# A change to a kernel

A Trainium2 kernel in raw Bass. Each change is traced through the code before it is run; then its result is given, and at the end why.

## The inputs

From the reference program:

~~~python
kernel_name = 'mk_dlrm_tower_d1_rec_r8_d5c9ba'
~~~

The reference program's inputs, by name, type and shape:

~~~text
dense_ctx: float32 [512, 16]
ids: int32 [512, 40]
tbl_0: float32 [1250, 32]
tbl_1: float32 [1250, 32]
tbl_2: float32 [12500, 32]
tbl_3: float32 [12500, 32]
tbl_4: float32 [1250, 32]
tbl_5: float32 [1000, 32]
tbl_6: float32 [12500, 32]
tbl_7: float32 [125000, 32]
tbl_8: float32 [1250, 32]
tbl_9: float32 [125000, 32]
tbl_10: float32 [1000, 32]
tbl_11: float32 [1000, 32]
tbl_12: float32 [1000, 32]
tbl_13: float32 [1000, 32]
tbl_14: float32 [12500, 32]
tbl_15: float32 [1000, 32]
tbl_16: float32 [125000, 32]
tbl_17: float32 [12500, 32]
tbl_18: float32 [12500, 32]
tbl_19: float32 [1000, 32]
tbl_20: float32 [125000, 32]
tbl_21: float32 [1250, 32]
tbl_22: float32 [125000, 32]
tbl_23: float32 [1000, 32]
tbl_24: float32 [1250, 32]
tbl_25: float32 [12500, 32]
tbl_26: float32 [1000, 32]
tbl_27: float32 [1250, 32]
tbl_28: float32 [125000, 32]
tbl_29: float32 [12500, 32]
tbl_30: float32 [12500, 32]
tbl_31: float32 [1250, 32]
tbl_32: float32 [1000, 32]
tbl_33: float32 [1250, 32]
tbl_34: float32 [1250, 32]
tbl_35: float32 [12500, 32]
tbl_36: float32 [1000, 32]
tbl_37: float32 [1250, 32]
tbl_38: float32 [12500, 32]
tbl_39: float32 [1000, 32]
W_top1: float32 [796, 512]
b_top1: float32 [512]
W_top2: float32 [512, 256]
b_top2: float32 [256]
W_top3: float32 [256, 1]
L0_rec_bilinear_matrices: float32 [780, 32, 32]
~~~

## The kernel

This version passes the check below.

~~~python
from contextlib import ExitStack
import numpy as np
import concourse.bass as bass
from concourse import mybir
F32 = mybir.dt.float32
I32 = mybir.dt.int32
F16 = mybir.dt.float16
BF16 = mybir.dt.bfloat16
ALU = mybir.AluOpType
ACT = mybir.ActivationFunctionType
P = 128
D = 32
FB = P // D
B = 512
BT = B // P
F = 40
NK = F // FB
F_PAIRS = F * (F - 1) // 2
DENSE = 16
N1, N2 = 512, 256
Y_TILES = FB
YB = B // Y_TILES
M1, M2 = N1 // P, N2 // P
ROWS = [1250, 1250, 12500, 12500, 1250, 1000, 12500, 125000, 1250, 125000, 1000, 1000, 1000, 1000, 12500, 1000, 125000,
        12500, 12500, 1000, 125000, 1250, 125000, 1000, 1250, 12500, 1000, 1250, 125000, 12500, 12500, 1250, 1000, 1250,
        1250, 12500, 1000, 1250, 12500, 1000]
OH_BLOCKS = (0, 1, 2, 3)
OH_ROWS = (1000, 1000, 1000, 1250)
OH_P = 125
OH_CHUNKS = [n // OH_P for n in OH_ROWS]
OH_FIRST = [sum(OH_CHUNKS[:j]) for j in range(len(OH_BLOCKS) + 1)]
OH_FIELDS = []
for _n in OH_ROWS:
    OH_FIELDS += [f for f in range(F) if ROWS[f] == _n and f not in OH_FIELDS][:FB]
OTHER_FIELDS = [f for f in range(F) if f not in OH_FIELDS]
SPLIT_AT = {(0, 4): 1, (1, 4): 2, (2, 4): 3}
ORDER = []
for _k in range(F // FB):
    _from = OH_FIELDS if _k in OH_BLOCKS else OTHER_FIELDS
    _n = len([f for f in ORDER if f in _from])
    ORDER += _from[_n:_n + FB]
assert sorted(ORDER) == list(range(F))
OWN_PAIRS = [[(3, 0), (3, 1), (3, 2)], [(0, 1), (1, 2), (2, 0)]]
OWN_ZERO = [(3, 3), (1, 3)]
assert sorted(tuple(sorted(p)) for p in sum(OWN_PAIRS, [])) == [(a, b) for a in range(FB) for b in range(a + 1, FB)]
def tile_plan():
    tiles = []
    for k in range(NK):
        tiles += [(k, None, k), (k, None, k)]
        tiles += [(k, s, i) for i in range(k) for s in range(FB)]
    return tiles
TILES = tile_plan()
NT = len(TILES)
NG = NT // 2
assert NT % 2 == 0
NBURST = -(-NT // FB)
BPC = D // FB
NC = -(-NBURST // BPC)
SHORT = NBURST - (NC - 1) * BPC
FIRST_SLOT = [k * (k - 1) // 2 + 2 * k for k in range(NK + 1)]
def chunk_of(m):
    return (0, m) if m < SHORT else (1 + (m - SHORT) // BPC, (m - SHORT) % BPC)
def ends_chunk(m):
    return m == NBURST - 1 or chunk_of(m)[0] != chunk_of(m + 1)[0]
def fields_of(t):
    k, s, i = TILES[t]
    if i == k:
        return [(u, ORDER[FB * k + s], ORDER[FB * k + u]) for s, u in OWN_PAIRS[t % 2]]
    return [(u, ORDER[FB * k + s], ORDER[FB * i + u]) for u in range(FB)]
assert (sorted(tuple(sorted(p[1:])) for t in range(NT) for p in fields_of(t))
        == [(a, b) for a in range(F) for b in range(a + 1, F)])
E_RING, PROD_RING, HOT_RING, RAW_RING = 4, 6, 4, 2
XT_AFTER = {3: 5, 4: 5, 5: 7, 6: 9, 7: 11, 8: 13, 9: 15}
HOT_BEFORE = {("transpose", 0): [(0, 8)], ("group", 0): [(1, 2)], ("transpose", 1): [(1, 6)], ("group", 1): [(2, 2)],
              ("group", 2): [(2, 2)], ("transpose", 2): [(2, 4)], ("group", 4): [(3, 3)], ("group", 5): [(3, 3)],
              ("group", 7): [(3, 3)], ("transpose", 3): [(3, 1)]}
EARLY = [((0, 1, 2), (40, 44, 50, 54)), ((3, 4), (72, 78, 84, 88))]
LATE = [(5, 0), (5, 1), (5, 2), (5, 3), (6, 0), (6, 1), (6, 2), (6, 3)]
W1_SPLIT = 3
W1_LOADS = {7: (0, W1_SPLIT), 8: (W1_SPLIT, NC)}
MLP_AT = 7
MLP_LOADS = 2 * 16
EARLY_MM = [(M1 * e + m, m, c, c == chunks[0], c == chunks[-1])
            for e, (chunks, _) in enumerate(EARLY) for m in range(M1) for c in chunks]
def step_plan():
    units = []
    for k in range(NK):
        g = k * k
        units.append((k, [g]))
        units += [(k, [g + 1 + 2 * i, g + 2 + 2 * i]) for i in range(k)]
    early_at = [at for chunks, ats in EARLY for at in ats for _ in chunks]
    steps = [("transpose", 0), ("group", 0), ("transpose", 1), ("group", 1), ("group", 2), ("group", 3), ("transpose", 2)]
    bursts = 0
    early = 0
    for k, groups in units[3:]:
        steps += [("group", g) for g in groups]
        g = groups[-1]
        while 2 * bursts + 1 <= g - 3:
            steps.append(("burst", bursts))
            bursts += 1
        transpose_next = g >= k * k + XT_AFTER.get(k + 1, NG) - 1 and ("transpose", k + 1) not in steps
        while early < len(early_at) and early_at[early] <= g:
            steps.append(("layer 1", early))
            early += 1
        if transpose_next and k + 1 < NK:
            steps.append(("transpose", k + 1))
    steps += [("burst", m) for m in range(bursts, NBURST)]
    steps += [("layer 1 late", n) for n in range(len(LATE))]
    with_hot = []
    chunks = [0] * len(OH_BLOCKS)
    for step in steps:
        for j, n in HOT_BEFORE.get(step, []):
            with_hot += [("hot", (j, c)) for c in range(chunks[j], chunks[j] + n)]
            chunks[j] += n
        with_hot.append(step)
    for j, k in enumerate(OH_BLOCKS):
        at = with_hot.index(("hot", (j, OH_CHUNKS[j] - 1)))
        assert at < with_hot.index(("transpose", k)) and (k == 0 or at > with_hot.index(("transpose", k - 1)))
    assert [k for what, k in with_hot if what == "transpose"] == list(range(NK))
    assert [j for what, j in with_hot if what == "layer 1"] == list(range(len(EARLY_MM)))
    return with_hot
STEPS = step_plan()
HOTS = [k for what, k in STEPS if what == "hot"]
assert sorted(HOTS) == [(j, c) for j in range(len(OH_BLOCKS)) for c in range(OH_CHUNKS[j])]
def is_last_hot(h):
    return h[1] == OH_CHUNKS[h[0]] - 1
def slot_free(n):
    if n < HOT_RING:
        return None, 0
    h = HOTS[n - HOT_RING]
    return ("block", OH_BLOCKS[h[0]]) if is_last_hot(h) else ("used", len([i for i in HOTS[:n - HOT_RING + 1]
                                                                             if not is_last_hot(i)]))
def t_pairs():
    begin = next(g for what, g in STEPS[STEPS.index(("transpose", OH_BLOCKS[2])):] if what == "group")
    pair, before, last_in = [], [], {}
    ring = [0, 1]
    for g in range(NG):
        if g == begin:
            ring.append(2)
        pair.append(ring.pop(0))
        ring.append(pair[-1])
        before.append(last_in.get(pair[-1]))
        last_in[pair[-1]] = g
    return pair, before
PAIR, PAIR_BEFORE = t_pairs()
assert sorted(PAIR[-3:]) == [0, 1, 2]
BANK_OF = {OH_BLOCKS[1]: "ps_z", OH_BLOCKS[2]: "ps_t"}
def shared_bank_waits():
    waits = {}
    blocks = units = 0
    user = None
    for step in STEPS:
        what, k = step
        if what == "transpose" and k not in BANK_OF or what == "hot" and OH_BLOCKS[k[0]] not in BANK_OF:
            b = k if what == "transpose" else OH_BLOCKS[k[0]]
            if user != b:
                assert user is None
                waits[step] = (blocks, units)
                user = b
            if what == "transpose":
                blocks, user = b + 1, None
        elif what == "layer 1":
            unit, _, _, first, last = EARLY_MM[k]
            if first:
                assert user is None
                waits[step] = (blocks, units)
            user = None if last else "layer 1"
            units = unit + 1
    return waits
SHARED_BANK_WAITS = shared_bank_waits()
FREE = FB * SHORT
assert NT == FB * NBURST and FREE + DENSE <= D
def z_row(t, target):
    c, v = chunk_of(t // FB)
    return P * c + D * (t % FB) + FB * v + target
def dlrm_tower(nc, ids, ids_oh_rows, small_tables, tables, w_pairs, dense_t, w1, w2, vectors, out):
    ctx = ExitStack()
    with ctx:
        def sb(name, shape, dt=F32):
            return ctx.enter_context(nc.sbuf_tensor(name, shape, dt))
        def sem(name):
            return ctx.enter_context(nc.semaphore(name))
        idx = sb("idx", [P, BT * F], I32)
        emb = sb("emb", [P, E_RING, BT, P])
        tbl_oh = sb("tbl_oh", [P, OH_FIRST[-1] * FB * D])
        ramp = sb("ramp", [P, OH_FIRST[-1]])
        warm = sb("warm", [P, OH_FIRST[-1]])
        late_w = sb("late_w", [P, max(NC * N1 + M1 * N2, OH_FIRST[-1] * FB * D)])
        late_z = sb("late_z", [P, max(NC + M1, RAW_RING * FB) * B])
        tbl_rest = late_w[:, 0:OH_FIRST[-1] * FB * D]
        tbl_last = sb("tbl_last", [P, OH_FIRST[-1] * FB * D], BF16)
        w1_sb = late_w[:, 0:NC * N1].rearrange("p (c n) -> p c n", c=NC)
        w2_sb = late_w[:, NC * N1:NC * N1 + M1 * N2].rearrange("p (c n) -> p c n", c=M1)
        ids_raw = late_z[:, 0:RAW_RING * FB * B].bitcast(I32).rearrange("p (k f b) -> p k f b", f=FB, b=B)
        ids_oh = sb("ids16", [P, len(OH_BLOCKS), FB, B], F16)
        zt = late_z[:, 0:NC * B].rearrange("p (c b) -> p c b", c=NC)
        h1_more = tbl_oh[:, 0:M1 * B].rearrange("p (m b) -> p m b", m=M1)
        h1_part = late_z[:, NC * B:(NC + M1) * B].rearrange("p (m b) -> p m b", m=M1)
        xt = sb("xt", [P, NK, B])
        hot = sb("hot", [P, HOT_RING, FB, B], BF16)
        w_sb = sb("w_sb", [P, FIRST_SLOT[NK] * P])
        prod = sb("prod", [P, PROD_RING, 2 * B])
        ones = sb("ones", [P, BPC * D])
        ident = sb("ident", [P, P])
        vec_sb = sb("vec_sb", [P, M2 + M1 + M2])
        w3_sb, b1_sb, b2_sb = vec_sb[:, 0:M2], vec_sb[:, M2:M2 + M1], vec_sb[:, M2 + M1:]
        h1 = prod[:, 0:2, :].rearrange("p r (h b) -> p (r h) b", b=B)
        h2 = prod[:, 2, :].rearrange("p (h b) -> p h b", b=B)
        y_sb = prod[:, 3, 0:YB]
        ps_t = [ctx.enter_context(nc.psum_tensor(f"ps_t{n}", [P, 2 * B], F32)) for n in range(3)]
        ps_z = ctx.enter_context(nc.psum_tensor("ps_z", [P, B], F32))
        ps_x = ctx.enter_context(nc.psum_tensor("ps_x", [P, B], F32))
        ps_block = {k: ps_z[:, :] if bank == "ps_z" else ps_t[2][:, 0:B] for k, bank in BANK_OF.items()}
        ps_late = [ps_x[:, :], ps_t[PAIR[NG - 3]][:, 0:B], ps_t[PAIR[NG - 3]][:, B:2 * B], ps_t[PAIR[NG - 2]][:, 0:B]]
        ps_h2 = [ps_t[PAIR[NG - 1]][:, m * B:(m + 1) * B] for m in range(M2)]
        ids_in = sem("ids_in")
        gathered = [sem(f"gathered{k}") for k in range(NK)]
        w_in = [sem(f"w_in{k}") for k in range(NK)]
        mlp_in = sem("mlp_in")
        w1_in = {chunks: sem(f"w1_in{chunks[0]}") for chunks in W1_LOADS.values()}
        ident_zero, ident_made = sem("ident_zero"), sem("ident_made")
        ones_zero, ones_made = sem("ones_zero"), sem("ones_made")
        ramp_made = sem("ramp_made")
        ids_raw_in = [[sem(f"ids_raw_in{j}_{half}") for half in range(2)] for j in range(len(OH_BLOCKS))]
        ids_oh_made = sem("ids_oh_made")
        tbl_in = [sem(f"tbl_in{j}") for j in range(len(OH_BLOCKS))]
        tbl_rest_made, tbl_last_made = sem("tbl_rest_made"), sem("tbl_last_made")
        hot_made, hot_used = sem("hot_made"), sem("hot_used")
        dense_in = sem("dense_in")
        h1_early, h1_kept = sem("h1_early"), sem("h1_kept")
        h1_joined = sem("h1_joined")
        h1_added = sem("h1_added")
        transposed = sem("transposed")
        moved = sem("moved")
        t_made = sem("t_made")
        multiplied = sem("multiplied")
        summed = sem("summed")
        z_moved = sem("z_moved")
        h1_made, h1_act = sem("h1_made"), sem("h1_act")
        h2_made, h2_act, h2_dve = sem("h2_made"), sem("h2_act"), sem("h2_dve")
        y_made, y_moved, y_out = sem("y_made"), sem("y_moved"), sem("y_out")
        block = ctx.enter_context(nc.Block())
        def upper_halves(words):
            return words.bitcast(BF16).rearrange("p (n half) -> p n half", half=2)[:, :, 1]
        def tbl_cols(j):
            return slice(OH_FIRST[j] * FB * D, OH_FIRST[j + 1] * FB * D)
        def hot_rows(j):
            return slice(OH_FIRST[j], OH_FIRST[j + 1])
        @block.sync
        def _(sp):
            def load_weights(k):
                cols = slice(FIRST_SLOT[k] * P, FIRST_SLOT[k + 1] * P)
                sp.dma_start(w_sb[:, cols], w_pairs[:, cols]).then_inc(w_in[k], 16)
            def load_small_tables(j):
                sp.dma_start(tbl_oh[:, tbl_cols(j)], small_tables[:, tbl_cols(j)]).then_inc(tbl_in[j], 16)
            def load_small_ids(j):
                if j >= RAW_RING:
                    sp.wait_ge(ids_oh_made, 2 * (j - RAW_RING + 1))
                for half in range(2):
                    sp.dma_start(ids_raw[:, j % RAW_RING, 2 * half:2 * half + 2, :].rearrange("p f b -> p (f b)"),
                                 ids_oh_rows[j, half * 2 * B:(half + 1) * 2 * B].partition_broadcast(P)
                                 ).then_inc(ids_raw_in[j][half], 16)
            sp.dma_start(idx[:, :], ids).then_inc(ids_in, 16)
            load_small_tables(0)
            load_small_ids(0)
            load_small_ids(1)
            load_small_tables(1)
            load_weights(0)
            load_small_ids(2)
            load_small_tables(2)
            load_small_ids(3)
            load_small_tables(3)
            for k in range(1, 4):
                load_weights(k)
            for k in range(4, NK):
                sp.wait_ge(transposed, k - 2)
                load_weights(k)
                if k == MLP_AT:
                    sp.dma_start(w2_sb, w2.rearrange("(c p) n -> p c n", p=P)).then_inc(mlp_in, 16)
                    sp.wait_ge(z_moved, 1)
                    sp.dma_start(zt[FREE:FREE + DENSE, 0, :], dense_t).then_inc(dense_in, 16)
                    sp.dma_start(vec_sb[:, :], vectors).then_inc(mlp_in, 16)
                if k in W1_LOADS:
                    c0, c1 = W1_LOADS[k]
                    sp.dma_start(w1_sb[:, c0:c1, :],
                                 w1[c0 * P:c1 * P, :].rearrange("(c p) n -> p c n", p=P)).then_inc(w1_in[c0, c1], 16)
            sp.wait_ge(y_moved, 1)
            sp.dma_start(out.rearrange("(q b) o -> q (o b)", q=Y_TILES), y_sb[0::D, :]).then_inc(y_out, 16)
            sp.wait_ge(y_out, 16)
        looked_up = [k for k in range(NK) if k not in OH_BLOCKS]
        @block.gpsimd
        def _(pool):
            nc.gpsimd.memset(ident[:, :], 0.0).then_inc(ident_zero, 1)
            pool.wait_ge(ident_zero, 1)
            nc.gpsimd.affine_select(out=ident[:, :], in_=ident[:, :], compare_op=ALU.not_equal, fill=1.0,
                                    base=0, pattern=[[-1, P]], channel_multiplier=1).then_inc(ident_made, 1)
            for j in range(len(OH_BLOCKS)):
                nc.gpsimd.iota(ramp[:, hot_rows(j)], pattern=[[1, OH_CHUNKS[j]]], base=0,
                               channel_multiplier=OH_CHUNKS[j], allow_small_or_imprecise_dtypes=True).then_inc(ramp_made, 1)
            pool.wait_ge(ids_in, 16)
            for n, k in enumerate(looked_up):
                if n >= E_RING:
                    pool.wait_ge(transposed, looked_up[n - E_RING] + 1)
                for u in range(FB):
                    field = ORDER[FB * k + u]
                    for t in range(BT):
                        at = t * F + field
                        nc.gpsimd.indirect_dma_start(
                            emb[:, n % E_RING, t, u * D:(u + 1) * D], None, tables[field],
                            bass.IndirectOffsetOnAxis(ap=idx[:, at:at + 1], axis=0)).then_inc(gathered[k], 16)
            for m in range(M1):
                pool.wait_ge(h1_kept, M1 * (len(EARLY) - 1) + m + 1)
                nc.gpsimd.tensor_tensor(h1_part[:, m, :], h1_part[:, m, :], h1_more[:, m, :],
                                        ALU.add).then_inc(h1_joined, 1)
        GATHERED = FB * BT * 16
        @block.scalar
        def _(act):
            act.wait_ge(ramp_made, len(OH_BLOCKS))
            nc.scalar.activation(warm[:, :], ramp[:, :], ACT.Copy)
            for j in range(len(OH_BLOCKS)):
                for half in range(2):
                    act.wait_ge(ids_raw_in[j][half], 16)
                    nc.scalar.activation(ids_oh[:, j, 2 * half:2 * half + 2, :],
                                         ids_raw[:, j % RAW_RING, 2 * half:2 * half + 2, :], ACT.Copy).then_inc(ids_oh_made, 1)
            for what, k in STEPS:
                if what == "transpose":
                    act.wait_ge(transposed, k + 1)
                    nc.scalar.activation(xt[:, k, :], ps_block.get(k, ps_x[:, :]), ACT.Copy).then_inc(moved, 1)
                elif what == "burst" and ends_chunk(k):
                    c = chunk_of(k)[0]
                    act.wait_ge(summed, k + 1)
                    nc.scalar.activation(zt[:, c, :], ps_z[:, :], ACT.Copy).then_inc(z_moved, 1)
                elif what == "layer 1" and EARLY_MM[k][4]:
                    unit, m = EARLY_MM[k][:2]
                    act.wait_ge(mlp_in, MLP_LOADS)
                    act.wait_ge(h1_early, unit + 1)
                    if unit >= M1:
                        nc.scalar.activation(h1_more[:, m, :], ps_x[:, :], ACT.Copy).then_inc(h1_kept, 1)
                    else:
                        nc.scalar.activation(h1_part[:, unit, :], ps_x[:, :], ACT.Identity,
                                             bias=b1_sb[:, unit:unit + 1]).then_inc(h1_kept, 1)
            for m in range(M1):
                act.wait_ge(h1_added, m + 1)
                nc.scalar.activation(h1[:, m, :], h1_part[:, m, :], ACT.Relu).then_inc(h1_act, 1)
            act.wait_ge(h2_made, 1)
            nc.scalar.activation(h2[:, 0, :], ps_h2[0], ACT.Relu, bias=b2_sb[:, 0:1]).then_inc(h2_act, 1)
        @block.vector
        def _(dve):
            def one_hot(n):
                j, c = HOTS[n]
                if n == 0 or HOTS[n - 1][0] != j:
                    dve.wait_ge(ids_oh_made, 2 * j + 2)
                what, count = slot_free(n)
                if what == "block":
                    dve.wait_ge(transposed, count + 1)
                elif what == "used":
                    dve.wait_ge(hot_used, count)
                at = OH_FIRST[j] + c
                nc.vector.tensor_scalar(hot[:, n % HOT_RING, :, :], ids_oh[:, j, :, :],
                                        ramp[:, at:at + 1], None, ALU.is_equal).then_inc(hot_made, 1)
            def split_table(j):
                cols = tbl_cols(j)
                dve.wait_ge(tbl_in[j], 16)
                nc.vector.tensor_tensor(tbl_rest[:, cols], tbl_oh[:, cols], upper_halves(tbl_oh[:, cols]),
                                        ALU.subtract).then_inc(tbl_rest_made, 1)
                dve.wait_ge(tbl_rest_made, j + 1)
                nc.vector.tensor_tensor(tbl_last[:, cols], tbl_rest[:, cols], upper_halves(tbl_rest[:, cols]),
                                        ALU.subtract).then_inc(tbl_last_made, 1)
            nc.vector.memset(ones[:, :], 0.0).then_inc(ones_zero, 1)
            dve.wait_ge(ones_zero, 1)
            for g in range(FB):
                nc.vector.memset(ones[g * D:(g + 1) * D, g::D + FB], 1.0).then_inc(ones_made, 1)
            dve.wait_ge(ramp_made, len(OH_BLOCKS))
            split_table(0)
            for n in range(HOT_RING - 1):
                one_hot(n)
            for what, k in STEPS:
                if what == "hot":
                    n = HOTS.index(k) + HOT_RING - 1
                    if n < len(HOTS):
                        one_hot(n)
                    if k in SPLIT_AT:
                        split_table(SPLIT_AT[k])
                elif what == "group":
                    g = k
                    kb, _, i = TILES[2 * g]
                    if i == kb:
                        dve.wait_ge(moved, kb + 1)
                    dve.wait_ge(t_made, g + 1)
                    if g >= PROD_RING:
                        dve.wait_ge(summed, (g - PROD_RING) // 2 + 1)
                    nc.vector.tensor_tensor(prod[:, g % PROD_RING, :].rearrange("p (i b) -> p i b", i=2),
                                            ps_t[PAIR[g]][:, :].rearrange("p (i b) -> p i b", i=2),
                                            xt[:, i:i + 1, :].broadcast_to([P, 2, B]), ALU.mult).then_inc(multiplied, 1)
            dve.wait_ge(h1_joined, M1)
            for m in range(M1):
                dve.wait_ge(h1_made, m + 1)
                nc.vector.tensor_tensor(h1_part[:, m, :], ps_late[m], h1_part[:, m, :],
                                        ALU.add).then_inc(h1_added, 1)
            dve.wait_ge(mlp_in, MLP_LOADS)
            dve.wait_ge(h2_made, 2)
            nc.vector.tensor_scalar(h2[:, 1, :], ps_h2[1], b2_sb[:, 1:2], 0.0,
                                    ALU.add, ALU.max).then_inc(h2_dve, 1)
            dve.wait_ge(y_made, 1)
            nc.vector.tensor_copy(y_sb, ps_z[:, 0:YB]).then_inc(y_moved, 1)
        @block.tensor
        def _(pe):
            for what, k in STEPS:
                if what == "hot":
                    j, c = k
                    n = HOTS.index(k)
                    bank = ps_block.get(OH_BLOCKS[j], ps_x[:, :])
                    if c == 0:
                        pe.wait_ge(tbl_last_made, j + 1)
                        blocks, units = SHARED_BANK_WAITS.get(("hot", k), (0, 0))
                        if blocks:
                            pe.wait_ge(moved, blocks)
                    pe.wait_ge(hot_made, n + 1)
                    cols = slice((OH_FIRST[j] + c) * FB * D, (OH_FIRST[j] + c + 1) * FB * D)
                    parts = [upper_halves(tbl_oh[0:OH_P, cols]), upper_halves(tbl_rest[0:OH_P, cols]), tbl_last[0:OH_P, cols]]
                    for part, values in enumerate(parts):
                        for s in range(FB):
                            last = nc.tensor.matmul(bank[s * D:(s + 1) * D, :], values[:, s * D:(s + 1) * D],
                                                    hot[0:OH_P, n % HOT_RING, s, :],
                                                    start=(c == 0 and part == 0), stop=(is_last_hot(k) and part == 2))
                    last.then_inc(transposed if is_last_hot(k) else hot_used, 1)
                elif what == "transpose" and k not in OH_BLOCKS:
                    blocks, units = SHARED_BANK_WAITS[what, k]
                    if blocks:
                        pe.wait_ge(moved, blocks)
                    if units:
                        pe.wait_ge(h1_kept, units)
                    pe.wait_ge(gathered[k], GATHERED)
                    for t in range(BT):
                        last = nc.tensor.transpose(ps_x[:, t * P:(t + 1) * P],
                                                   emb[:, looked_up.index(k) % E_RING, t, :], ident[:, :])
                    last.then_inc(transposed, 1)
                elif what == "group":
                    g = k
                    if PAIR_BEFORE[g] is not None:
                        pe.wait_ge(multiplied, PAIR_BEFORE[g] + 1)
                    elif PAIR[g] == 2:
                        pe.wait_ge(moved, OH_BLOCKS[2] + 1)
                    kk, _, i = TILES[2 * g]
                    if i == kk:
                        pe.wait_ge(w_in[kk], 16)
                        pe.wait_ge(moved, kk + 1)
                    for half in range(2):
                        o = ps_t[PAIR[g]][:, half * B:(half + 1) * B]
                        if i == kk:
                            at = (FIRST_SLOT[kk] + half) * P
                            for s, u in OWN_PAIRS[half] + [OWN_ZERO[half]]:
                                last = nc.tensor.matmul(o[u * D:(u + 1) * D, :],
                                                        w_sb[s * D:(s + 1) * D, at + u * D:at + (u + 1) * D],
                                                        xt[s * D:(s + 1) * D, kk, :], start=True, stop=True)
                        else:
                            s = TILES[2 * g + half][1]
                            at = (FIRST_SLOT[kk] + 2 + i) * P
                            last = nc.tensor.matmul(o, w_sb[s * D:(s + 1) * D, at:at + P], xt[s * D:(s + 1) * D, kk, :],
                                                    start=True, stop=True)
                    last.then_inc(t_made, 1)
                elif what == "burst":
                    m = k
                    if m == 0:
                        pe.wait_ge(ones_made, FB)
                        pe.wait_ge(moved, OH_BLOCKS[1] + 1)
                    pe.wait_ge(multiplied, min(2 * m + 2, NG))
                    c, v = chunk_of(m)
                    if v == 0 and c >= 1:
                        pe.wait_ge(z_moved, c)
                    for t in range(FB * m, min(FB * (m + 1), NT)):
                        q = t % FB
                        last = nc.tensor.matmul(ps_z[q * D:(q + 1) * D, :], ones[:, v * D:(v + 1) * D],
                                                prod[:, t // 2 % PROD_RING, t % 2 * B:(t % 2 + 1) * B],
                                                start=(v == 0), stop=ends_chunk(m))
                    last.then_inc(summed, 1)
                elif what == "layer 1 late":
                    c, m = LATE[k]
                    if c == LATE[0][0]:
                        if m == 0:
                            pe.wait_ge(moved, NK)
                            pe.wait_ge(h1_kept, M1 * len(EARLY))
                        else:
                            pe.wait_ge(multiplied, NG - 2 if m < 3 else NG - 1)
                    pe.wait_ge(z_moved, c + 1)
                    last = nc.tensor.matmul(ps_late[m], w1_sb[:, c, m * P:(m + 1) * P], zt[:, c, :],
                                            start=(c == LATE[0][0]), stop=(c == NC - 1))
                    if c == NC - 1:
                        last.then_inc(h1_made, 1)
                elif what == "layer 1":
                    unit, m, c, first, is_last = EARLY_MM[k]
                    if first:
                        pe.wait_ge(moved, SHARED_BANK_WAITS[what, k][0])
                        pe.wait_ge(w1_in[(0, W1_SPLIT) if c < W1_SPLIT else (W1_SPLIT, NC)], 16)
                        if c == 0:
                            pe.wait_ge(dense_in, 16)
                        if unit >= 1:
                            pe.wait_ge(h1_kept, unit)
                    pe.wait_ge(z_moved, c + 1)
                    last = nc.tensor.matmul(ps_x[:, :], w1_sb[:, c, m * P:(m + 1) * P], zt[:, c, :],
                                            start=first, stop=is_last)
                    if is_last:
                        last.then_inc(h1_early, 1)
            pe.wait_ge(multiplied, NG)
            pe.wait_ge(mlp_in, MLP_LOADS)
            for c in range(M1):
                pe.wait_ge(h1_act, c + 1)
                for m in range(M2):
                    last = nc.tensor.matmul(ps_h2[m], w2_sb[:, c, m * P:(m + 1) * P], h1[:, c, :],
                                            start=(c == 0), stop=(c == M1 - 1))
                    if c == M1 - 1:
                        last.then_inc(h2_made, 1)
            pe.wait_ge(h2_act, 1)
            pe.wait_ge(h2_dve, 1)
            for c in range(M2):
                for q in range(Y_TILES):
                    last = nc.tensor.matmul(ps_z[q * D:q * D + 1, 0:YB], w3_sb[:, c:c + 1], h2[:, c, q * YB:(q + 1) * YB],
                                            start=(c == 0), stop=(c == M2 - 1), tile_position=(0, q * D))
            last.then_inc(y_made, 1)
def pair_index():
    i, j = np.triu_indices(F, k=1)
    at = np.zeros((F, F), np.int64)
    at[i, j] = np.arange(F_PAIRS)
    return at
def laid_out_weights(w):
    at = pair_index()
    o = np.zeros((FB, D, FIRST_SLOT[NK], FB, D), w.dtype)
    for k in range(NK):
        for i in range(k + 1):
            pairs = ([(half, s, u) for half in range(2) for s, u in OWN_PAIRS[half]] if i == k
                     else [(2 + i, s, u) for s in range(FB) for u in range(FB)])
            for slot, s, u in pairs:
                src, tgt = ORDER[FB * k + s], ORDER[FB * i + u]
                o[s, :, FIRST_SLOT[k] + slot, u, :] = w[at[tgt, src]].T if tgt < src else w[at[src, tgt]]
    return o.reshape(P, FIRST_SLOT[NK] * P)
def laid_out_w1(w1):
    at = pair_index()
    o = np.zeros((NC * P, w1.shape[1]), w1.dtype)
    for t in range(NT):
        for u, src, tgt in fields_of(t):
            o[z_row(t, u)] = w1[at[min(src, tgt), max(src, tgt)]]
    o[FREE:FREE + DENSE] = w1[F_PAIRS:]
    return o
def laid_out_small_tables(tables):
    t = np.zeros((P, OH_FIRST[-1], FB, D), tables[0].dtype)
    for j, n in enumerate(OH_CHUNKS):
        rows = np.stack(tables[FB * j:FB * j + FB]).reshape(FB, OH_P, n, D)
        t[0:OH_P, OH_FIRST[j]:OH_FIRST[j + 1]] = rows.transpose(1, 2, 0, 3)
    return t.reshape(P, OH_FIRST[-1] * FB * D)
def kernel(**inputs):
    import concourse.bacc as bacc
    from concourse.bass_utils import run_bass_kernel_spmd
    a = {n: np.asarray(v) for n, v in inputs.items()}
    w_pairs = laid_out_weights(a["L0_rec_bilinear_matrices"])
    arrays = {
        "ids": np.ascontiguousarray(a["ids"].reshape(BT, P, F).transpose(1, 0, 2)).reshape(P, BT * F),
        "ids_oh": np.ascontiguousarray(a["ids"].T[OH_FIELDS]).reshape(len(OH_BLOCKS), FB * B),
        "small_tables": laid_out_small_tables([a[f"tbl_{f}"] for f in OH_FIELDS]),
        "w_pairs": w_pairs,
        "dense_t": np.ascontiguousarray(a["dense_ctx"].T),
        "w1": laid_out_w1(a["W_top1"]),
        "w2": a["W_top2"],
        "vectors": np.concatenate([a["W_top3"].reshape(M2, P).T, a["b_top1"].reshape(M1, P).T,
                                   a["b_top2"].reshape(M2, P).T], axis=1),
    }
    for f in OTHER_FIELDS:
        arrays[f"tbl_{f}"] = a[f"tbl_{f}"]
    nc = bacc.Bacc("TRN2", target_bir_lowering=False, num_devices=1)
    ap = {n: nc.dram_tensor(n, v.shape, mybir.dt.from_np(v.dtype), kind="ExternalInput").ap() for n, v in arrays.items()}
    out = nc.dram_tensor("y", (B, 1), F32, kind="ExternalOutput").ap()
    dlrm_tower(nc, ap["ids"], ap["ids_oh"], ap["small_tables"], {f: ap[f"tbl_{f}"] for f in OTHER_FIELDS},
               ap["w_pairs"],
               ap["dense_t"], ap["w1"], ap["w2"], ap["vectors"], out)
    r = run_bass_kernel_spmd(nc, [arrays], core_ids=[0])
    return r.results[0]["y"]
~~~

## The check

Each version is built for the chip and then run in the instruction-level simulator with its race detector on. The run must end, and the outputs must be finite and agree with the reference within bounds. A version can fail by a data race, a semaphore race, a deadlock, NaN or inf, wrong values, a read of memory that it has not written, or a refusal by the build. The simulator fills memory that was never written with NaN and refuses most reads of bytes that still belong to an earlier tile.

## Change 1, to the kernel above

~~~diff
--- before.py
+++ after.py
@@ -33,7 +33,8 @@
 for _n in OH_ROWS:
     OH_FIELDS += [f for f in range(F) if ROWS[f] == _n and f not in OH_FIELDS][:FB]
 OTHER_FIELDS = [f for f in range(F) if f not in OH_FIELDS]
-SPLIT_AT = {(0, 4): 1, (1, 4): 2, (2, 4): 3}
+SPLIT_AT = {(0, 4): 1, (1, 4): 2, (2, 3): 3}
+ON_ACT = [(1, 6), (2, 1), (2, 4), (2, 7), (3, 1), (3, 4), (3, 7)]
 ORDER = []
 for _k in range(F // FB):
     _from = OH_FIELDS if _k in OH_BLOCKS else OTHER_FIELDS
@@ -69,16 +70,16 @@
     return [(u, ORDER[FB * k + s], ORDER[FB * i + u]) for u in range(FB)]
 assert (sorted(tuple(sorted(p[1:])) for t in range(NT) for p in fields_of(t))
         == [(a, b) for a in range(F) for b in range(a + 1, F)])
-E_RING, PROD_RING, HOT_RING, RAW_RING = 4, 6, 4, 2
+E_RING, PROD_RING, DVE_RING, ACT_RING = 4, 6, 4, 2
 XT_AFTER = {3: 5, 4: 5, 5: 7, 6: 9, 7: 11, 8: 13, 9: 15}
 HOT_BEFORE = {("transpose", 0): [(0, 8)], ("group", 0): [(1, 2)], ("transpose", 1): [(1, 6)], ("group", 1): [(2, 2)],
               ("group", 2): [(2, 2)], ("transpose", 2): [(2, 4)], ("group", 4): [(3, 3)], ("group", 5): [(3, 3)],
               ("group", 7): [(3, 3)], ("transpose", 3): [(3, 1)]}
-EARLY = [((0, 1, 2), (40, 44, 50, 54)), ((3, 4), (72, 78, 84, 88))]
-LATE = [(5, 0), (5, 1), (5, 2), (5, 3), (6, 0), (6, 1), (6, 2), (6, 3)]
+EARLY = [((0, 1), (26, 30, 34, 40)), ((2, 3), (56, 62, 68, 76)), ((4, 5), (88, 92, 96, 99))]
+LATE = [(6, 0), (6, 1), (6, 2), (6, 3)]
 W1_SPLIT = 3
-W1_LOADS = {7: (0, W1_SPLIT), 8: (W1_SPLIT, NC)}
-MLP_AT = 7
+W1_LOADS = {6: (0, W1_SPLIT), 7: (W1_SPLIT, NC)}
+MLP_AT = 6
 MLP_LOADS = 2 * 16
 EARLY_MM = [(M1 * e + m, m, c, c == chunks[0], c == chunks[-1])
             for e, (chunks, _) in enumerate(EARLY) for m in range(M1) for c in chunks]
@@ -122,13 +123,15 @@
 STEPS = step_plan()
 HOTS = [k for what, k in STEPS if what == "hot"]
 assert sorted(HOTS) == [(j, c) for j in range(len(OH_BLOCKS)) for c in range(OH_CHUNKS[j])]
+DVE_HOTS = [h for h in HOTS if h not in ON_ACT]
+ACT_HOTS = [h for h in HOTS if h in ON_ACT]
 def is_last_hot(h):
     return h[1] == OH_CHUNKS[h[0]] - 1
-def slot_free(n):
-    if n < HOT_RING:
+def slot_free(hots, n, ring):
+    if n < ring:
         return None, 0
-    h = HOTS[n - HOT_RING]
-    return ("block", OH_BLOCKS[h[0]]) if is_last_hot(h) else ("used", len([i for i in HOTS[:n - HOT_RING + 1]
+    h = hots[n - ring]
+    return ("block", OH_BLOCKS[h[0]]) if is_last_hot(h) else ("used", len([i for i in hots[:n - ring + 1]
                                                                              if not is_last_hot(i)]))
 def t_pairs():
     begin = next(g for what, g in STEPS[STEPS.index(("transpose", OH_BLOCKS[2])):] if what == "group")
@@ -184,20 +187,24 @@
         emb = sb("emb", [P, E_RING, BT, P])
         tbl_oh = sb("tbl_oh", [P, OH_FIRST[-1] * FB * D])
         ramp = sb("ramp", [P, OH_FIRST[-1]])
-        warm = sb("warm", [P, OH_FIRST[-1]])
+        neg_ramp = sb("neg_ramp", [P, OH_FIRST[-1]])
         late_w = sb("late_w", [P, max(NC * N1 + M1 * N2, OH_FIRST[-1] * FB * D)])
-        late_z = sb("late_z", [P, max(NC + M1, RAW_RING * FB) * B])
+        late_z = sb("late_z", [P, (NC + M1) * B])
         tbl_rest = late_w[:, 0:OH_FIRST[-1] * FB * D]
         tbl_last = sb("tbl_last", [P, OH_FIRST[-1] * FB * D], BF16)
         w1_sb = late_w[:, 0:NC * N1].rearrange("p (c n) -> p c n", c=NC)
         w2_sb = late_w[:, NC * N1:NC * N1 + M1 * N2].rearrange("p (c n) -> p c n", c=M1)
-        ids_raw = late_z[:, 0:RAW_RING * FB * B].bitcast(I32).rearrange("p (k f b) -> p k f b", f=FB, b=B)
+        n_small = len(OH_FIELDS)
+        ids_raw = sb("ids_raw", [n_small, B], I32)
+        ids_few = sb("ids_few", [n_small, B], F16)
+        to_all = sb("to_all", [n_small, n_small, P], F16)
         ids_oh = sb("ids16", [P, len(OH_BLOCKS), FB, B], F16)
         zt = late_z[:, 0:NC * B].rearrange("p (c b) -> p c b", c=NC)
-        h1_more = tbl_oh[:, 0:M1 * B].rearrange("p (m b) -> p m b", m=M1)
+        h1_more = tbl_oh[:, 0:2 * M1 * B].rearrange("p (m b) -> p m b", m=2 * M1)
         h1_part = late_z[:, NC * B:(NC + M1) * B].rearrange("p (m b) -> p m b", m=M1)
         xt = sb("xt", [P, NK, B])
-        hot = sb("hot", [P, HOT_RING, FB, B], BF16)
+        hot_dve = sb("hot_dve", [P, DVE_RING, FB, B], BF16)
+        hot_act = sb("hot_act", [P, ACT_RING, FB, B], BF16)
         w_sb = sb("w_sb", [P, FIRST_SLOT[NK] * P])
         prod = sb("prod", [P, PROD_RING, 2 * B])
         ones = sb("ones", [P, BPC * D])
@@ -211,7 +218,7 @@
         ps_z = ctx.enter_context(nc.psum_tensor("ps_z", [P, B], F32))
         ps_x = ctx.enter_context(nc.psum_tensor("ps_x", [P, B], F32))
         ps_block = {k: ps_z[:, :] if bank == "ps_z" else ps_t[2][:, 0:B] for k, bank in BANK_OF.items()}
-        ps_late = [ps_x[:, :], ps_t[PAIR[NG - 3]][:, 0:B], ps_t[PAIR[NG - 3]][:, B:2 * B], ps_t[PAIR[NG - 2]][:, 0:B]]
+        ps_late = [ps_t[PAIR[NG - 3 + m // 2]][:, m % 2 * B:(m % 2 + 1) * B] for m in range(M1)]
         ps_h2 = [ps_t[PAIR[NG - 1]][:, m * B:(m + 1) * B] for m in range(M2)]
         ids_in = sem("ids_in")
         gathered = [sem(f"gathered{k}") for k in range(NK)]
@@ -221,11 +228,14 @@
         ident_zero, ident_made = sem("ident_zero"), sem("ident_made")
         ones_zero, ones_made = sem("ones_zero"), sem("ones_made")
         ramp_made = sem("ramp_made")
-        ids_raw_in = [[sem(f"ids_raw_in{j}_{half}") for half in range(2)] for j in range(len(OH_BLOCKS))]
-        ids_oh_made = sem("ids_oh_made")
+        neg_ramp_made = sem("neg_ramp_made")
+        ids_raw_in, ids_few_made, to_all_made = sem("ids_raw_in"), sem("ids_few_made"), sem("to_all_made")
+        ids_spread, ids_oh_made = sem("ids_spread"), sem("ids_oh_made")
         tbl_in = [sem(f"tbl_in{j}") for j in range(len(OH_BLOCKS))]
         tbl_rest_made, tbl_last_made = sem("tbl_rest_made"), sem("tbl_last_made")
-        hot_made, hot_used = sem("hot_made"), sem("hot_used")
+        hot_made_dve, hot_made_act = sem("hot_made_dve"), sem("hot_made_act")
+        hot_used_dve, hot_used_act = sem("hot_used_dve"), sem("hot_used_act")
+        distance_made = sem("distance_made")
         dense_in = sem("dense_in")
         h1_early, h1_kept = sem("h1_early"), sem("h1_kept")
         h1_joined = sem("h1_joined")
@@ -240,6 +250,12 @@
         h2_made, h2_act, h2_dve = sem("h2_made"), sem("h2_act"), sem("h2_dve")
         y_made, y_moved, y_out = sem("y_made"), sem("y_moved"), sem("y_out")
         block = ctx.enter_context(nc.Block())
+        def wait_slot(engine, hots, n, ring, used):
+            what, count = slot_free(hots, n, ring)
+            if what == "block":
+                engine.wait_ge(transposed, count + 1)
+            elif what == "used":
+                engine.wait_ge(used, count)
         def upper_halves(words):
             return words.bitcast(BF16).rearrange("p (n half) -> p n half", half=2)[:, :, 1]
         def tbl_cols(j):
@@ -253,22 +269,12 @@
                 sp.dma_start(w_sb[:, cols], w_pairs[:, cols]).then_inc(w_in[k], 16)
             def load_small_tables(j):
                 sp.dma_start(tbl_oh[:, tbl_cols(j)], small_tables[:, tbl_cols(j)]).then_inc(tbl_in[j], 16)
-            def load_small_ids(j):
-                if j >= RAW_RING:
-                    sp.wait_ge(ids_oh_made, 2 * (j - RAW_RING + 1))
-                for half in range(2):
-                    sp.dma_start(ids_raw[:, j % RAW_RING, 2 * half:2 * half + 2, :].rearrange("p f b -> p (f b)"),
-                                 ids_oh_rows[j, half * 2 * B:(half + 1) * 2 * B].partition_broadcast(P)
-                                 ).then_inc(ids_raw_in[j][half], 16)
+            sp.dma_start(ids_raw[:, :], ids_oh_rows).then_inc(ids_raw_in, 16)
             sp.dma_start(idx[:, :], ids).then_inc(ids_in, 16)
             load_small_tables(0)
-            load_small_ids(0)
-            load_small_ids(1)
             load_small_tables(1)
             load_weights(0)
-            load_small_ids(2)
             load_small_tables(2)
-            load_small_ids(3)
             load_small_tables(3)
             for k in range(1, 4):
                 load_weights(k)
@@ -308,21 +314,36 @@
                         nc.gpsimd.indirect_dma_start(
                             emb[:, n % E_RING, t, u * D:(u + 1) * D], None, tables[field],
                             bass.IndirectOffsetOnAxis(ap=idx[:, at:at + 1], axis=0)).then_inc(gathered[k], 16)
-            for m in range(M1):
-                pool.wait_ge(h1_kept, M1 * (len(EARLY) - 1) + m + 1)
-                nc.gpsimd.tensor_tensor(h1_part[:, m, :], h1_part[:, m, :], h1_more[:, m, :],
+            for n in range((len(EARLY) - 1) * M1):
+                m = n % M1
+                pool.wait_ge(h1_kept, M1 + n + 1)
+                if n >= M1:
+                    pool.wait_ge(h1_joined, n - M1 + 1)
+                nc.gpsimd.tensor_tensor(h1_part[:, m, :], h1_part[:, m, :], h1_more[:, n, :],
                                         ALU.add).then_inc(h1_joined, 1)
         GATHERED = FB * BT * 16
         @block.scalar
         def _(act):
+            def one_hot(n):
+                j, c = ACT_HOTS[n]
+                wait_slot(act, ACT_HOTS, n, ACT_RING, hot_used_act)
+                o = hot_act[:, n % ACT_RING, :, :]
+                at = OH_FIRST[j] + c
+                nc.scalar.activation(o, ids_oh[:, j, :, :], ACT.Abs, bias=neg_ramp[:, at:at + 1]).then_inc(distance_made, 1)
+                act.wait_ge(distance_made, n + 1)
+                nc.scalar.activation(o, o, ACT.Relu, bias=1.0, scale=-1.0).then_inc(hot_made_act, 1)
             act.wait_ge(ramp_made, len(OH_BLOCKS))
-            nc.scalar.activation(warm[:, :], ramp[:, :], ACT.Copy)
-            for j in range(len(OH_BLOCKS)):
-                for half in range(2):
-                    act.wait_ge(ids_raw_in[j][half], 16)
-                    nc.scalar.activation(ids_oh[:, j, 2 * half:2 * half + 2, :],
-                                         ids_raw[:, j % RAW_RING, 2 * half:2 * half + 2, :], ACT.Copy).then_inc(ids_oh_made, 1)
+            nc.scalar.activation(neg_ramp[:, :], ramp[:, :], ACT.Copy, scale=-1.0).then_inc(neg_ramp_made, 1)
+            for h in range(2 * len(OH_BLOCKS)):
+                act.wait_ge(ids_spread, h + 1)
+                nc.scalar.activation(ids_oh[:, h // 2, h % 2 * 2:h % 2 * 2 + 2, :].rearrange("p f b -> p (f b)"),
+                                     ps_t[h % 3][:, :], ACT.Copy).then_inc(ids_oh_made, 1)
+            act.wait_ge(neg_ramp_made, 1)
+            act.wait_ge(ids_oh_made, 2 * len(OH_BLOCKS))
+            one_hot(0)
             for what, k in STEPS:
+                if what == "hot" and k in ACT_HOTS and ACT_HOTS.index(k) + 1 < len(ACT_HOTS):
+                    one_hot(ACT_HOTS.index(k) + 1)
                 if what == "transpose":
                     act.wait_ge(transposed, k + 1)
                     nc.scalar.activation(xt[:, k, :], ps_block.get(k, ps_x[:, :]), ACT.Copy).then_inc(moved, 1)
@@ -335,7 +356,7 @@
                     act.wait_ge(mlp_in, MLP_LOADS)
                     act.wait_ge(h1_early, unit + 1)
                     if unit >= M1:
-                        nc.scalar.activation(h1_more[:, m, :], ps_x[:, :], ACT.Copy).then_inc(h1_kept, 1)
+                        nc.scalar.activation(h1_more[:, unit - M1, :], ps_x[:, :], ACT.Copy).then_inc(h1_kept, 1)
                     else:
                         nc.scalar.activation(h1_part[:, unit, :], ps_x[:, :], ACT.Identity,
                                              bias=b1_sb[:, unit:unit + 1]).then_inc(h1_kept, 1)
@@ -347,17 +368,13 @@
         @block.vector
         def _(dve):
             def one_hot(n):
-                j, c = HOTS[n]
-                if n == 0 or HOTS[n - 1][0] != j:
+                j, c = DVE_HOTS[n]
+                if n == 0 or DVE_HOTS[n - 1][0] != j:
                     dve.wait_ge(ids_oh_made, 2 * j + 2)
-                what, count = slot_free(n)
-                if what == "block":
-                    dve.wait_ge(transposed, count + 1)
-                elif what == "used":
-                    dve.wait_ge(hot_used, count)
+                wait_slot(dve, DVE_HOTS, n, DVE_RING, hot_used_dve)
                 at = OH_FIRST[j] + c
-                nc.vector.tensor_scalar(hot[:, n % HOT_RING, :, :], ids_oh[:, j, :, :],
-                                        ramp[:, at:at + 1], None, ALU.is_equal).then_inc(hot_made, 1)
+                nc.vector.tensor_scalar(hot_dve[:, n % DVE_RING, :, :], ids_oh[:, j, :, :],
+                                        ramp[:, at:at + 1], None, ALU.is_equal).then_inc(hot_made_dve, 1)
             def split_table(j):
                 cols = tbl_cols(j)
                 dve.wait_ge(tbl_in[j], 16)
@@ -366,19 +383,25 @@
                 dve.wait_ge(tbl_rest_made, j + 1)
                 nc.vector.tensor_tensor(tbl_last[:, cols], tbl_rest[:, cols], upper_halves(tbl_rest[:, cols]),
                                         ALU.subtract).then_inc(tbl_last_made, 1)
+            dve.wait_ge(ident_made, 1)
+            nc.vector.tensor_copy(to_all[:, :, :], ident[0:n_small, 0:n_small].rearrange("p (f a) -> p f a", a=1)
+                                  .broadcast_to([n_small, n_small, P])).then_inc(to_all_made, 1)
+            dve.wait_ge(ids_raw_in, 16)
+            nc.vector.tensor_copy(ids_few[:, :], ids_raw[:, :]).then_inc(ids_few_made, 1)
             nc.vector.memset(ones[:, :], 0.0).then_inc(ones_zero, 1)
             dve.wait_ge(ones_zero, 1)
             for g in range(FB):
                 nc.vector.memset(ones[g * D:(g + 1) * D, g::D + FB], 1.0).then_inc(ones_made, 1)
             dve.wait_ge(ramp_made, len(OH_BLOCKS))
             split_table(0)
-            for n in range(HOT_RING - 1):
+            for n in range(DVE_RING - 1):
                 one_hot(n)
             for what, k in STEPS:
                 if what == "hot":
-                    n = HOTS.index(k) + HOT_RING - 1
-                    if n < len(HOTS):
-                        one_hot(n)
+                    if k in DVE_HOTS:
+                        n = DVE_HOTS.index(k) + DVE_RING - 1
+                        if n < len(DVE_HOTS):
+                            one_hot(n)
                     if k in SPLIT_AT:
                         split_table(SPLIT_AT[k])
                 elif what == "group":
@@ -392,8 +415,8 @@
                     nc.vector.tensor_tensor(prod[:, g % PROD_RING, :].rearrange("p (i b) -> p i b", i=2),
                                             ps_t[PAIR[g]][:, :].rearrange("p (i b) -> p i b", i=2),
                                             xt[:, i:i + 1, :].broadcast_to([P, 2, B]), ALU.mult).then_inc(multiplied, 1)
-            dve.wait_ge(h1_joined, M1)
             for m in range(M1):
+                dve.wait_ge(h1_joined, (len(EARLY) - 2) * M1 + m + 1)
                 dve.wait_ge(h1_made, m + 1)
                 nc.vector.tensor_tensor(h1_part[:, m, :], ps_late[m], h1_part[:, m, :],
                                         ALU.add).then_inc(h1_added, 1)
@@ -405,25 +428,41 @@
             nc.vector.tensor_copy(y_sb, ps_z[:, 0:YB]).then_inc(y_moved, 1)
         @block.tensor
         def _(pe):
+            pe.wait_ge(to_all_made, 1)
+            pe.wait_ge(ids_few_made, 1)
+            for h in range(2 * len(OH_BLOCKS)):
+                if h >= 3:
+                    pe.wait_ge(ids_oh_made, h - 2)
+                for f in range(2):
+                    last = nc.tensor.matmul(ps_t[h % 3][:, f * B:(f + 1) * B], to_all[:, 2 * h + f, :], ids_few[:, :],
+                                            start=True, stop=True)
+                last.then_inc(ids_spread, 1)
             for what, k in STEPS:
                 if what == "hot":
                     j, c = k
-                    n = HOTS.index(k)
+                    if k in ACT_HOTS:
+                        n = ACT_HOTS.index(k)
+                        hot, made, used = hot_act[0:OH_P, n % ACT_RING, :, :], hot_made_act, hot_used_act
+                    else:
+                        n = DVE_HOTS.index(k)
+                        hot, made, used = hot_dve[0:OH_P, n % DVE_RING, :, :], hot_made_dve, hot_used_dve
                     bank = ps_block.get(OH_BLOCKS[j], ps_x[:, :])
                     if c == 0:
                         pe.wait_ge(tbl_last_made, j + 1)
                         blocks, units = SHARED_BANK_WAITS.get(("hot", k), (0, 0))
                         if blocks:
                             pe.wait_ge(moved, blocks)
-                    pe.wait_ge(hot_made, n + 1)
+                        if OH_BLOCKS[j] == OH_BLOCKS[2]:
+                            pe.wait_ge(ids_oh_made, 2 * len(OH_BLOCKS))
+                    pe.wait_ge(made, n + 1)
                     cols = slice((OH_FIRST[j] + c) * FB * D, (OH_FIRST[j] + c + 1) * FB * D)
                     parts = [upper_halves(tbl_oh[0:OH_P, cols]), upper_halves(tbl_rest[0:OH_P, cols]), tbl_last[0:OH_P, cols]]
                     for part, values in enumerate(parts):
                         for s in range(FB):
                             last = nc.tensor.matmul(bank[s * D:(s + 1) * D, :], values[:, s * D:(s + 1) * D],
-                                                    hot[0:OH_P, n % HOT_RING, s, :],
+                                                    hot[:, s, :],
                                                     start=(c == 0 and part == 0), stop=(is_last_hot(k) and part == 2))
-                    last.then_inc(transposed if is_last_hot(k) else hot_used, 1)
+                    last.then_inc(transposed if is_last_hot(k) else used, 1)
                 elif what == "transpose" and k not in OH_BLOCKS:
                     blocks, units = SHARED_BANK_WAITS[what, k]
                     if blocks:
@@ -441,6 +480,8 @@
                         pe.wait_ge(multiplied, PAIR_BEFORE[g] + 1)
                     elif PAIR[g] == 2:
                         pe.wait_ge(moved, OH_BLOCKS[2] + 1)
+                    else:
+                        pe.wait_ge(ids_oh_made, 2 * len(OH_BLOCKS))
                     kk, _, i = TILES[2 * g]
                     if i == kk:
                         pe.wait_ge(w_in[kk], 16)
@@ -476,17 +517,11 @@
                     last.then_inc(summed, 1)
                 elif what == "layer 1 late":
                     c, m = LATE[k]
-                    if c == LATE[0][0]:
-                        if m == 0:
-                            pe.wait_ge(moved, NK)
-                            pe.wait_ge(h1_kept, M1 * len(EARLY))
-                        else:
-                            pe.wait_ge(multiplied, NG - 2 if m < 3 else NG - 1)
+                    pe.wait_ge(multiplied, NG - 2 + m // 2)
                     pe.wait_ge(z_moved, c + 1)
                     last = nc.tensor.matmul(ps_late[m], w1_sb[:, c, m * P:(m + 1) * P], zt[:, c, :],
-                                            start=(c == LATE[0][0]), stop=(c == NC - 1))
-                    if c == NC - 1:
-                        last.then_inc(h1_made, 1)
+                                            start=True, stop=True)
+                    last.then_inc(h1_made, 1)
                 elif what == "layer 1":
                     unit, m, c, first, is_last = EARLY_MM[k]
                     if first:
~~~

### Trace

1. The hunks in order:
- `SPLIT_AT` moves to (2, 3); `ON_ACT` names seven one-hot chunks.
- `HOT_RING` and `RAW_RING` become `DVE_RING` 4 and `ACT_RING` 2.
- `EARLY` becomes three chunk pairs, `LATE` only chunk 6; `W1_LOADS` and `MLP_AT` move one k earlier, and `W1_SPLIT` stays 3.
- `slot_free` takes a list and a ring.
- SBUF: `neg_ramp`, `ids_raw` [16,512], `ids_few`, `to_all`, `hot_dve`, `hot_act`; `h1_more` doubles over `tbl_oh`.
- `ps_late` moves wholly into `ps_t`; new semaphores for ids and hots.
- SP: one id DMA. Pool: eight adds. ACT: spread copies and its one-hots. DVE: `to_all`, `ids_few`. PE: spread matmuls, hot selection, a new `else` wait in groups, late waits reduced.

2. Constants. NT = 20 + 4·45 = 200, NG = 100, NBURST = 50, BPC = 8, NC = 7, SHORT = 2. `OH_CHUNKS` = 8, 8, 8, 10, so 34 chunks and 4352 table columns. Chunk 0 ends at burst 1, and chunk c at burst 8c+1.

3. Space, bytes per partition: idx 640, emb 8192, tbl_oh 17408, ramps 272, late_w 18432, late_z 22528, tbl_last 8704, ids_oh 16384, xt 20480, hots 16384+8192, ids_raw 2048, ids_few 1024, to_all 4096, w_sb 33280, prod 24576, ones 1024, ident 512, vec 32. The total is 204208, against about 212992 usable by the Trainium skill's SBUF page. It fits. PSUM is unchanged at 8 banks.

4. Ids path. `sp.dma_start(ids_raw[:, :], ids_oh_rows)` has a [16,512] destination, while `kernel` still reshapes `ids_oh` to (4, 2048). Element count and contiguous order agree; field 4j+f is row 4j+f in both readings. Whether the builder accepts different shapes with equal counts is not shown, so this stays a risk and not a finding.

5. Spread. `to_all[:, 2*h+f, :]` is [16,128] with ones only on row 2h+f, so the matmul gives row 2h+f of `ids_few` on all 128 partitions. Ids up to 1249 are exact in fp16. Each half output is 512 fp32, one bank. For h = 3, PE waits `ids_oh_made` ≥ 1, which is h = 0's evacuation of the same `ps_t[0]`; h = 7 waits 5, which covers h = 4. Group first uses of pairs 0 and 1 wait 8 by the new `else`; block 2 in `ps_t[2]` waits 8 too. PE waits `to_all_made`, DVE waits `ident_made`, and Pool waits for nothing of theirs, so there is no cycle.

6. ACT one-hots. Are both values exact? `Abs(id - ramp)` is an integer; bf16 rounding never brings a nonzero integer below 1, so `Relu(1 - d)` is 1 or 0. The second activation waits `distance_made` ≥ n+1, and ACT waits `neg_ramp_made` and all 8 `ids_oh_made` first. Ring: n = 2 waits `hot_used_act` ≥ 1 for (1,6). n = 5 reuses (2,7)'s slot; that is a last chunk, so it waits `transposed` ≥ 3. n = 6 waits used ≥ 4, counting (1,6), (2,1), (2,4), (3,1). Each is issued at the step of hot n-1, whose predecessors PE can already run. No deadlock.

7. DVE. The ring advances only on DVE hots, and PE waits on the matching `made`. `split_table(3)` at (2,3) needs only `tbl_in[3]`. No table is overwritten early: at k = 6 SP waits `transposed` ≥ 4, so all hot matmuls reading `tbl_rest` have completed before `w1_sb` and `w2_sb` land there.

8. SP order at k = 6: `load_weights(6)`, w2, wait `z_moved` ≥ 1, dense, vectors, w1 chunks 0..2. `z_moved` = 1 needs only bursts 0 and 1, thus groups of low k. At k = 7 come `load_weights(7)` and w1 chunks 3..6 on `w1_in[(3,7)]`. No cycle.

9. Early layer 1. `EARLY_MM` unit 0 uses chunks 0, 1 at g = 26; `z_moved` ≥ 2 needs burst 9, emitted once g ≥ 22. Unit 4 uses chunks 2, 3 at g = 56; chunk 3 ends at burst 25, emitted once g ≥ 54. Unit 8 uses 4, 5 at 88; burst 41 needs g ≥ 86. Placement is good.
Now the weight wait:
`if first:` ... `pe.wait_ge(w1_in[(0, W1_SPLIT) if c < W1_SPLIT else (W1_SPLIT, NC)], 16)`.
It runs once per unit, with the unit's first c. Unit 4: first c = 2 < 3, so it waits `w1_in[(0,3)]`. Its second matmul has c = 3 and `first` False, so it waits only `z_moved` ≥ 4 and reads `w1_sb[:, 3, 0:128]`.

10. Is chunk 3's load ordered by something else? It is written by the k = 7 DMA with `w1_in[(3,7)]`. That semaphore is waited only where a first c is ≥ 3: unit 8, at g = 88. ACT's `mlp_in` wait concerns w2 and vectors. SP itself never waits for that DMA. `w_in[7]`, waited at g = 49, belongs to a DMA issued before it; `w_in[8]` is waited at g = 64, after unit 4 at g = 56. The Trainium skill's DMA page says only the completion semaphore at its full count shows the data landed. The old pairs (0,1,2) and (3,4) each lay inside one load; the new pair (2,3) straddles the split. The DMA write and the matmul read are unordered.

11. Remaining places. Late: `pe.wait_ge(multiplied, NG - 2 + m // 2)` gives 98, 98, 99, 99, so pairs of groups 97 and 98 are read before overwrite; `ps_h2` uses the third pair after `multiplied` ≥ 100. Pool: n = 4..7 waits `h1_kept` ≥ 9..12 and `h1_joined` ≥ n-3, and DVE waits `h1_joined` ≥ 5+m. `h1_more` takes 4096 of 4352 columns, free after the hot matmuls. These close.

12. The fault is step 10: PE's first chunk-3 matmul of unit 4 reads `w1_sb` bytes with no wait on their DMA, on every schedule. By time the DMA probably landed long before, so values would likely be right, and the race detector is what reports it. The (4, 2048) source shape could instead stop the build, but no printed rule settles that. Forecast: a data race on `w1_sb` chunk 3.

Verdict before the run: it fails with a data race (chance of passing: 5 in 100).

### Result

The version failed with a data race.

~~~text
RaceCondition: Single-core race (core 0)
READ(late_w) without proper synchronization with prior op WRITE(late_w) that updates w1_in3 to 16, but this READ only waited on w1_in3 >= 0. The prior op is SDMA packets on HWDGE queue of SP (qSPDynamicHW) engines 0,1,2,3,4,5,6,7,8,9,10,11,12,13,14,15 (#18 on engine 0).
Prior Instruction I-75 :  SP DMACopy out=[dt.float32@late_w_set+1536:[[4608, 128], [512, 4], [1, 512]]] in=[dt.float32@w1_set+196608:[[512, 128], [65536, 4], [1, 512]]] queue=qSPDynamicHW mode=Copy oob_is_err=True cce_op=AluOpType.bypass single_packet=False ant_dge_precooked=True  update:S[w1_in3]+=16
Current Instruction I-1852 :  PE Matmult wait:S[z_moved]>=4 out=[dt.float32@ps_x_set:[[512, 128], [1, 512]]] in=[dt.float32@late_z_set+1536:[[5632, 128], [1, 512]], dt.float32@late_w_set+1536:[[4608, 128], [1, 128]]] start_tensor_calc=False stop_tensor_calc=True tile_size=(128, 128) tile_position=(0, 0)  update:S[h1_early]++1
~~~

## Trying a fix

Step 10 found it. I-1852 is unit 4's chunk-3 matmul, which counts 0 on `w1_in3`; I-75 writes chunks 3 to 6. A repair must order chunk 3's load before the matmuls that read chunk 3; setting `W1_SPLIT` to 4 keeps every early pair inside one load.

~~~diff
--- before.py
+++ after.py
@@ -78,5 +78,5 @@
 EARLY = [((0, 1), (26, 30, 34, 40)), ((2, 3), (56, 62, 68, 76)), ((4, 5), (88, 92, 96, 99))]
 LATE = [(6, 0), (6, 1), (6, 2), (6, 3)]
-W1_SPLIT = 3
+W1_SPLIT = 4
 W1_LOADS = {6: (0, W1_SPLIT), 7: (W1_SPLIT, NC)}
 MLP_AT = 6
~~~

Unit 4 now waits for the load of chunks 0 to 3, and unit 8 for chunks 4 to 6, which also covers late chunk 6 by PE program order. Space is unchanged. The larger first load still starts after `transposed` reaches 4, when `tbl_rest` is no longer read. The remaining risk is a later fault hidden by this one, such as in the doubled `h1_more` or the late banks; their waits close on reading. Chance of passing: 90 in 100.

The patched version passed the check.

The run confirms the order; the patched version was not run on a chip. The patch cures the fault: units 4 to 7 now wait on the load holding chunks 2 and 3. It also orders more than units 0 to 3 need: they read only chunks 0 and 1, and now also wait for chunk 3. The wait under `if first:` could instead be made before each chunk's matmul. The new chunk pairs stay.

## Why change 1 failed

The rule, that only the completion semaphore's full count shows landed data, comes from the Trainium skill's DMA page. Before the change, the groups `(0, 1, 2)` and `(3, 4)` each lay inside one load, so one wait per unit sufficed.

A chip could be harmed: a late load would leave finite `tbl_rest` data there. The DMA is issued early, so this is likely rare; not run.

The trace in hindsight. Steps 9 and 10 decided it, with the exact matmul and semaphore.

Step 10's "unit 8, at g = 88" is too narrow: units 8 to 11 each wait on that semaphore. The g values are thresholds: step 9's "at g = 56" is really after group 57, since the k = 7 units end at the odd groups 49 to 63 and 57 is the first end at or past 56; likewise 27 for 26 and 89 for 88. The `w_in[8]` wait at group 64 still comes later.

Step 5's "Pool waits for nothing of theirs" holds up to `ident_made` and `ramp_made`, which is all its conclusion needs: later Pool waits for PE's `transposed`.

Step 4's doubt is settled: the build took the (4, 2048) source.

To carry over. When a wait runs once per accumulation group and picks its semaphore from the group's first chunk, check after any change to the groups or the loads that each group lies inside one load, or that every further load it reads is waited for before its first read.
